# A change to a kernel

A Trainium2 kernel in raw Bass for eight cores. Each change is traced through the code before it is run; then its result is given, and at the end why.

## The inputs

From the reference program:

~~~python
kernel_name = 'mk_macaron_d1_jaxref_1024_ad44dd'
def setup_inputs(seed: int = 0):
    np.random.seed(seed)
    _w = jnp.asarray
    def _L0_attn_setup():
        import jax, jax.numpy as jnp
        import numpy as np
        EMBED_DIM = 1024
        NUM_HEADS = 16
        D_K = EMBED_DIM // NUM_HEADS
        MAX_LEN = 1024
        BATCH = 4
        SEQ = 1024
        key = jax.random.key(seed)
        ks = jax.random.split(key, 6)
        s = 1.0 / np.sqrt(EMBED_DIM)
        return {'x': jax.random.normal(ks[0], (BATCH, SEQ, EMBED_DIM), jnp.float32), 'Wq': jax.random.normal(ks[1], (EMBED_DIM, EMBED_DIM), jnp.float32) * s, 'bq': jnp.zeros((EMBED_DIM,), jnp.float32), 'Wk': jax.random.normal(ks[2], (EMBED_DIM, EMBED_DIM), jnp.float32) * s, 'bk': jnp.zeros((EMBED_DIM,), jnp.float32), 'Wv': jax.random.normal(ks[3], (EMBED_DIM, EMBED_DIM), jnp.float32) * s, 'bv': jnp.zeros((EMBED_DIM,), jnp.float32), 'Wo': jax.random.normal(ks[4], (EMBED_DIM, EMBED_DIM), jnp.float32) * s, 'bo': jnp.zeros((EMBED_DIM,), jnp.float32), 'rel_table': jax.random.normal(ks[5], (2 * MAX_LEN - 1, D_K), jnp.float32)}
    _L0_attn_in = _L0_attn_setup()
    def _L0_ffn_setup():
        import jax, jax.numpy as jnp
        import numpy as np
        DM = 1024
        NEXPERTS = 32
        EXPERTSETS = 4
        EXPERTSIZE = 32
        BATCH, SEQ = (4, 2048)
        key = jax.random.key(seed)
        k0, k1, k2, k3 = jax.random.split(key, 4)
        scale = 0.02
        x = jax.random.normal(k0, (BATCH, SEQ, DM), jnp.float32)
        controller = jax.random.normal(k1, (DM, NEXPERTS, EXPERTSETS), jnp.float32) * scale
        f1 = jax.random.normal(k2, (DM, NEXPERTS, EXPERTSETS, EXPERTSIZE), jnp.float32) * scale
        bias = jnp.zeros((NEXPERTS, EXPERTSETS, EXPERTSIZE), jnp.float32)
        f2 = jax.random.normal(k3, (NEXPERTS, EXPERTSETS, EXPERTSIZE, DM), jnp.float32) * scale
        return {'x': x, 'controller': controller, 'f1': f1, 'bias': bias, 'f2': f2}
    _L0_ffn_in = _L0_ffn_setup()
    _d = {
        "L0_attn_x": _L0_attn_in["x"],
        "L0_attn_Wq": _L0_attn_in["Wq"],
        "L0_attn_bq": _L0_attn_in["bq"],
        "L0_attn_Wk": _L0_attn_in["Wk"],
        "L0_attn_bk": _L0_attn_in["bk"],
        "L0_attn_Wv": _L0_attn_in["Wv"],
        "L0_attn_bv": _L0_attn_in["bv"],
        "L0_attn_Wo": _L0_attn_in["Wo"],
        "L0_attn_bo": _L0_attn_in["bo"],
        "L0_attn_rel_table": _L0_attn_in["rel_table"],
        "L0_ffn_controller": _L0_ffn_in["controller"],
        "L0_ffn_f1": _L0_ffn_in["f1"],
        "L0_ffn_bias": _L0_ffn_in["bias"],
        "L0_ffn_f2": _L0_ffn_in["f2"],
    }
    _x0 = _d["L0_attn_x"]
    _d["L0_attn_x"] = jax.random.normal(jax.random.fold_in(jax.random.key(seed), 1), (8, 2048, 1024), dtype=_x0.dtype)
    del _x0
    return _d
~~~

## The kernel

This version passes the check below. Parts that the changes do not touch are left out, as marked.

~~~python
import numpy as np
from contextlib import ExitStack
import concourse.bass as bass
import concourse.mybir as mybir
from concourse.bass_utils import run_bass_kernel_spmd
from concourse.ap import AP
F32 = mybir.dt.float32
AF = mybir.ActivationFunctionType
ALU = mybir.AluOpType
AX = mybir.AxisListType
S = 2048
DM = 1024
NPAIR = 8
NT = 16
NES = 128
TG = 32
FF = 32
NG = 64
QW = 2175
SCRW = 52736
DO_FFN1 = True
DO_ATTN = True
DO_FFN2 = True
DBG = ""
class Bld:
    ENGS = ("sync", "gpsimd", "tensor", "vector", "scalar")
    def __init__(self, nc, stack):
        self.nc = nc
        self.stack = stack
        self.th = {e: [] for e in self.ENGS}
        self.sems = {}
        self.cnt = {}
    def sem(self, name):
        self.sems[name] = self.stack.enter_context(self.nc.semaphore(name))
        self.cnt[name] = 0
    def wait(self, eng, semname, val):
        if val is None or val <= 0:
            return
        s = self.sems[semname]
        self.th[eng].append(lambda e, s=s, v=val: e.wait_ge(s, v))
    def op(self, eng, fn, inc=None, n=1):
        if inc is None:
            self.th[eng].append(fn)
            return None
        self.cnt[inc] += n
        s = self.sems[inc]
        self.th[eng].append(lambda e, fn=fn, s=s, n=n: fn(e).then_inc(s, n))
        return self.cnt[inc]
    def dma(self, eng, out, in_, inc):
        return self.op(eng, lambda e, o=out, i=in_: e.dma_start(out=o, in_=i),
                       inc=inc, n=16)
def build_nc():
    nc = bass.Bass("TRN2", target_bir_lowering=False)
    x = nc.dram_tensor("x", [S, DM], F32, kind="ExternalInput").ap()
    wqt = nc.dram_tensor("wqt", [DM, DM], F32, kind="ExternalInput").ap()
    wkt = nc.dram_tensor("wkt", [DM, DM], F32, kind="ExternalInput").ap()
    wvt = nc.dram_tensor("wvt", [DM, DM], F32, kind="ExternalInput").ap()
    wot = nc.dram_tensor("wot", [DM, DM], F32, kind="ExternalInput").ap()
    bqs = nc.dram_tensor("bqs", [128, 8], F32, kind="ExternalInput").ap()
    bks = nc.dram_tensor("bks", [128, 8], F32, kind="ExternalInput").ap()
    bvrep = nc.dram_tensor("bvrep", [128, DM], F32, kind="ExternalInput").ap()
    borep = nc.dram_tensor("borep", [128, DM], F32, kind="ExternalInput").ap()
    gttd = nc.dram_tensor("gttd", [128, 2047], F32, kind="ExternalInput").ap()
    ctrlc = nc.dram_tensor("ctrlc", [128, 1024], F32, kind="ExternalInput").ap()
    f1r = nc.dram_tensor("f1r", [DM, NES * FF], F32, kind="ExternalInput").ap()
    f1b = nc.dram_tensor("f1b", [1, NES * FF], F32, kind="ExternalInput").ap()
    f1brep = nc.dram_tensor("f1brep", [32, NES * FF], F32, kind="ExternalInput").ap()
    f2r = nc.dram_tensor("f2r", [NES * FF, DM], F32, kind="ExternalInput").ap()
    identh = nc.dram_tensor("identh", [128, 128], F32, kind="ExternalInput").ap()
    tie4h = nc.dram_tensor("tie4h", [128, 128], F32, kind="ExternalInput").ap()
    out = nc.dram_tensor("out", [S, DM], F32, kind="ExternalOutput").ap()
    xs1 = nc.dram_tensor("xs1", [S, DM], F32).ap()
    xs2 = nc.dram_tensor("xs2", [S, DM], F32).ap()
    aofm = nc.dram_tensor("aofm", [DM, S], F32).ap()
    qsl = nc.dram_tensor("qsl", [3 * 256, QW], F32).ap()
    zdr = nc.dram_tensor("zdr", [4, 128], F32).ap()
    itb = nc.dram_tensor("itb", [NES * NG, DM], F32).ap()
    hsc = nc.dram_tensor("hsc", [S, DM], F32).ap()
    with ExitStack() as stack:
        SCR = stack.enter_context(nc.sbuf_tensor("SCR", [128, SCRW], F32))
        IDENT = stack.enter_context(nc.sbuf_tensor("IDENT", [128, 128], F32))
        TIE4 = stack.enter_context(nc.sbuf_tensor("TIE4", [128, 128], F32))
        EPS = stack.enter_context(nc.sbuf_tensor("EPS", [128, 1], F32))
        PS = stack.enter_context(nc.psum_tensor("PS", [128, 4096], F32))
        P0 = PS[:, 0:2560]
        P1 = PS[:, 2560:3584]
        P2 = PS[:, 3584:4096]
        b = Bld(nc, stack)
        for s_ in ("ld", "sx", "so", "fla", "flb", "fba", "fbb", "fbc", "fbd",
                   "gm", "qwa", "qwb", "qwc", "gra", "grb", "grc",
                   "iwa", "iwb", "rha", "rhb", "xta", "xtb", "aow",
                   "hw", "hr", "lxa", "lxb", "lxc", "lxd",
                   "rga", "rgb", "rgc", "rgd", "rhc", "rhd",
                   "xsa", "xsb", "wka", "wva", "wqa", "aox", "sp",
                   "zwa", "zwb", "zra", "zrb",
                   "pe", "ac", "ve"):
            b.sem(s_)
        DMA_SEMS = ("ld", "sx", "so", "fla", "flb", "fba", "fbb", "fbc", "fbd",
                    "qwa", "qwb", "qwc",
                    "gra", "grb", "grc", "iwa", "iwb", "rha", "rhb",
                    "xta", "xtb", "aow", "hw", "hr", "lxa", "lxb", "lxc", "lxd",
                    "rga", "rgb", "rgc", "rgd", "rhc", "rhd",
                    "xsa", "xsb", "wka", "wva", "wqa", "aox", "sp",
                    "zwa", "zwb", "zra", "zrb")
        def barrier(eng):
            for s_ in DMA_SEMS + ("gm", "pe", "ac", "ve"):
                b.wait(eng, s_, b.cnt[s_])
        def scr(lo, hi, p0=0, p1=128):
            return SCR[p0:p1, lo:hi]
        GTT = 0
        CT = 4096
        BVR = 5120
        BOR = 6144
        BQ = 7168
        BK = 7176
        STT = 7184
        ONES = 7264
        SMALL = 7280
        XA = 7296
        HBASE = XA + 16384
        TAIL = HBASE + 16384
        assert TAIL + 8448 <= SCRW
        b.dma("sync", SCR[:, CT:CT + 1024], ctrlc[:, :], "ld")
        b.dma("sync", SCR[:, BVR:BVR + 1024], bvrep[:, :], "ld")
        b.dma("sync", SCR[:, BOR:BOR + 1024], borep[:, :], "ld")
        b.dma("sync", SCR[:, BQ:BQ + 8], bqs[:, :], "ld")
        b.dma("sync", SCR[:, BK:BK + 8], bks[:, :], "ld")
        b.dma("sync", IDENT[:, :], identh[:, :], "ld")
        b.dma("sync", TIE4[:, :], tie4h[:, :], "ld")
        consts_ld = b.cnt["ld"]
        b.op("gpsimd", lambda e: e.memset(EPS[:, :], 1e-5), inc="gm", n=1)
        b.op("gpsimd", lambda e: e.memset(scr(ONES, ONES + 64, 0, 1), 1.0),
             inc="gm", n=1)
        consts_gp = b.cnt["gm"]
        def emit_ln(src_hbm, mode):
            barrier("sync")
            LXS = ("lxa", "lxb", "lxc", "lxd")
            lx_ld = []
            for ch in range(4):
                src_ap = AP(src_hbm.tensor, src_hbm.offset + 512 * DM * ch,
                            [[DM, 128], [128 * DM, 4], [1, DM]])
                lx_ld.append(b.dma("sync",
                                   AP(SCR[:, :].tensor, XA + 4096 * ch,
                                      [[SCRW, 128], [DM, 4], [1, DM]]),
                                   src_ap, LXS[ch]))
            vsum = 0
            for ch in range(4):
                b.wait("vector", LXS[ch], lx_ld[ch])
                vsum = b.op("vector",
                            lambda e, ch=ch: e.reduce_sum(
                                scr(STT + 4 * ch, STT + 4 * ch + 4),
                                AP(SCR[:, :].tensor, XA + 4096 * ch,
                                   [[SCRW, 128], [DM, 4], [1, DM]]),
                                axis=AX.X),
# ... lines 155 to 165 left out
            vmean = b.op("vector",
                         lambda e: e.tensor_scalar(
                             scr(STT + 32, STT + 48), scr(STT, STT + 16),
                             1.0 / DM, None, ALU.mult),
                         inc="ve")
            b.wait("vector", "ve", vmean)
            vmsq = b.op("vector",
                        lambda e: e.tensor_tensor(
                            scr(SMALL, SMALL + 16), scr(STT + 32, STT + 48),
                            scr(STT + 32, STT + 48), ALU.mult),
                        inc="ve")
            b.wait("vector", "ac", acs)
            b.wait("vector", "ve", vmsq)
            vvar = b.op("vector",
                        lambda e: e.scalar_tensor_tensor(
                            scr(STT + 48, STT + 64), scr(STT + 16, STT + 32),
                            1.0 / DM, scr(SMALL, SMALL + 16),
                            ALU.mult, ALU.subtract),
                        inc="ve")
            b.wait("scalar", "ve", vvar)
            b.wait("scalar", "gm", consts_gp)
            a1 = b.op("scalar",
                      lambda e: e.activation(scr(SMALL, SMALL + 16),
                                             scr(STT + 48, STT + 64),
                                             AF.Ln, bias=EPS[:, 0:1], scale=1.0),
                      inc="ac")
            b.wait("scalar", "ac", a1)
            a2 = b.op("scalar",
                      lambda e: e.activation(scr(STT + 64, STT + 80),
                                             scr(SMALL, SMALL + 16),
                                             AF.Exp, scale=-0.5),
                      inc="ac")
            b.wait("vector", "ac", a2)
# ... lines 199 to 244 left out
        def emit_ffn(src_hbm, dst_hbm, h_ve):
            PRMP = XA + 0
            HFM = XA + 8192
            STG = XA + 8192
            INT = XA + 9216
            ITS = XA + 9728
# ... lines 251 to 255 left out
            XT = XA + 10240
            DS = HBASE + 8192
# ... lines 258 to 366 left out
            def load_f2(j):
                if j >= len(es_seq):
                    return
                slot = j % 4
                b.wait("sync", "pe", f2_rd[slot])
                f2_ld[slot] = b.dma(
                    "sync", scr(F2S[slot], F2S[slot] + 1024, 0, 32),
                    f2r[32 * es_seq[j]:32 * es_seq[j] + 32, :], F2SEM[slot])
# ... lines 375 to 380 left out
            NPK = len(es0_seq)
# ... lines 382 to 411 left out
            for gh in range(2):
                for grp in range(2):
# ... lines 414 to 537 left out
                    def emit_tail(st):
# ... lines 539 to 560 left out
                        for e4 in range(4):
# ... lines 562 to 596 left out
                            ac_hist[f2_idx] = acv
                            b.wait("gpsimd", "ac", acv)
                            gp_prev_it[its2] = b.dma(
                                "gpsimd",
# ... lines 601 to 620 left out
            b.wait("sync", "ve", b.cnt["ve"])
            b.wait("gpsimd", "pe", b.cnt["pe"])
            b.wait("gpsimd", "ve", b.cnt["ve"])
            b.wait("scalar", "pe", b.cnt["pe"])
            b.wait("scalar", "ve", b.cnt["ve"])
            b.wait("tensor", "ve", b.cnt["ve"])
            RHSS = (RHS2, RHS2 + 4096, DS, DS + 4096)
            RSEM_S = ("rha", "rhb", "rhc", "rhd")
            RSEM_G = ("rga", "rgb", "rgc", "rgd")
            def load_rhs(t):
                slot = t % 4
                lasts = [0, 0]
                for a in range(4):
                    g = 4 * t + a
                    src = AP(itb.tensor, g * DM, [[NG * DM, 128], [1, DM]])
                    eng = "sync" if a % 2 == 0 else "gpsimd"
                    sem = RSEM_S[slot] if a % 2 == 0 else RSEM_G[slot]
                    lasts[a % 2] = b.dma(eng,
                                         SCR[:, RHSS[slot] + 1024 * a:
                                             RHSS[slot] + 1024 * (a + 1)],
                                         src, sem)
                return lasts
            def load_xt(t, slot):
                return b.dma("scalar",
                             SCR[:, XT + 1024 * slot:XT + 1024 * (slot + 1)],
                             src_hbm[128 * t:128 * (t + 1), :],
                             "xsa" if slot == 0 else "xsb")
            pre_rhs = [load_rhs(0), load_rhs(1), load_rhs(2)]
            pre_xt = [load_xt(0, 0)]
# ... lines 650 to 653 left out
            for t in range(NT):
                if t + 3 < NT:
                    if t >= 1:
                        b.wait("sync", "pe", pesc_hist[t - 1])
                        b.wait("gpsimd", "pe", pesc_hist[t - 1])
                    pre_rhs.append(load_rhs(t + 3))
                if t + 1 < NT:
# ... lines 661 to 680 left out
                b.wait("vector", "pe", pesc_hist[t])
                b.wait("vector", "xsa" if t % 2 == 0 else "xsb", pre_xt[t])
                vres_hist[t] = b.op("vector",
                                    lambda e, t=t: e.scalar_tensor_tensor(
                                        SCR[:, XT + 1024 * (t % 2):
                                            XT + 1024 * (t % 2) + 1024],
                                        P1[:, 0:1024], 0.5,
                                        SCR[:, XT + 1024 * (t % 2):
                                            XT + 1024 * (t % 2) + 1024],
                                        ALU.mult, ALU.add),
                                    inc="ve")
                b.wait("sync", "ve", vres_hist[t])
                if t >= 1:
                    b.wait("sync", "so", st_hist[t - 1])
                st_last = b.dma("sync", dst_hbm[128 * t:128 * (t + 1), :],
                                SCR[:, XT + 1024 * (t % 2):
                                    XT + 1024 * (t % 2) + 1024], "so")
                st_hist[t] = st_last
            return st_last
        def emit_attn(src_hbm, dst_hbm, hfm_ve):
            NEG = -3.0e38
            GT, AOT, BO2 = 0, 2048, 0
            PT = (3072, 4096)
            WQ, WK, WV = 6144, 46208, 47232
            SR = (XA, XA + 4096, XA + 8192)
            QT = XA + 12288
            KT = (TAIL + 2048, XA + 14336)
            VT = (TAIL + 4096, TAIL)
            QS = (TAIL + 8192, TAIL + 9472, TAIL + 10752)
            WO = TAIL + 2048
            AOF = HBASE
            XT = SR[2]
            MX, NM, ZZ, BQS = STT, STT + 16, STT + 32, STT + 48
            RZ = (TAIL + 12032, TAIL + 12160)
            NIT = 16 * NPAIR
            BK_Q, BK_C, BK_T, BK_PV, BK_PJ = 0, 1024, 2048, 3072, 3584
            def ap(off, dims, p0=0, np_=128):
                return AP(SCR[:, :].tensor, p0 * SCRW + off, [[SCRW, np_]] + dims)
            def pap(off, dims, p0=0, np_=128):
                return AP(PS[:, :].tensor, PS[:, :].offset + p0 * 4096 + off,
                          [[4096, np_]] + dims)
            def wt(eng, *toks):
                for t in toks:
                    if t is not None:
                        b.wait(eng, t[0], t[1])
            SEM = {"tensor": "pe", "scalar": "ac", "vector": "ve", "gpsimd": "gm"}
            def do(eng, fn, sig=True):
                if not sig:
                    b.op(eng, fn)
                    return None
                return (SEM[eng], b.op(eng, fn, inc=SEM[eng]))
            def dma(eng, out, in_, sem):
                return (sem, b.dma(eng, out, in_, sem))
            def mm(out, lhsT, rhs, start, stop, sig=False, tr=False):
                if tr:
                    return do("tensor", lambda e: e.matmul(
                        out, lhsT, rhs, start=start, stop=stop,
                        is_transpose=True), sig)
                return do("tensor", lambda e: e.matmul(
                    out, lhsT, rhs, start=start, stop=stop), sig)
            before = [(s_, b.cnt[s_]) for s_ in ("pe", "ac", "ve", "gm")]
            wt("tensor", ("ve", hfm_ve))
            wt("scalar", ("ve", hfm_ve), ("pe", b.cnt["pe"]))
            wt("vector", ("pe", b.cnt["pe"]))
            wt("gpsimd", *before)
            wt("sync", *before)
            def load_w(src, off, p, sem):
                return dma("sync", ap(off, [[128, 8], [1, 128]]),
                           AP(src.tensor, 128 * p,
                              [[DM, 128], [128 * DM, 8], [1, 128]]), sem)
            w_k = load_w(wkt, WK, 0, "wka")
            w_v = load_w(wvt, WV, 0, "wva")
            w_q = load_w(wqt, WQ, 0, "wqa")
            gt_ld = dma("sync", ap(GT, [[1, 2047]]), gttd[:, :], "ld")
            wt("vector", ("ld", b.cnt["ld"]))
            bq_tok = do("vector", lambda e: e.tensor_scalar(
                scr(BQS, BQS + 8), scr(BQ, BQ + 8), 0.125, None, ALU.mult))
            wt("scalar", bq_tok)
            state = {"pj": None, "q": [None] * 4, "k": [None, None],
                     "v": [None, None], "wk": w_k, "wv": w_v, "wq": w_q}
            def proj_qk_piece(p, dst, woff, bof, scale, wtok, nb, part):
                if part == 0:
                    wt("tensor", wtok, state["pj"])
                tok = None
                for m in (2 * part, 2 * part + 1):
                    tok = mm(PS[:, BK_PJ:BK_PJ + 512],
                             ap(woff + 128 * m, [[1, 128]]),
                             ap(HBASE + 2048 * m + 512 * nb, [[1, 512]]),
                             m == 0, m == 7, sig=(m == 7))
                if part < 3:
                    return None
                wt("scalar", tok)
                state["pj"] = do("scalar", lambda e: e.activation(
                    ap(dst + 512 * nb, [[1, 512]]), PS[:, BK_PJ:BK_PJ + 512],
                    AF.Identity, bias=scr(bof + p, bof + p + 1), scale=scale))
                return tok
            def proj_v_piece(p, c):
                wt("tensor", state["wv"] if c == 0 else None, state["pj"])
                tok = None
                for m in range(8):
                    tok = mm(PS[:, BK_PJ:BK_PJ + 128],
                             ap(HBASE + 2048 * m + 128 * c, [[1, 128]]),
                             ap(WV + 128 * m, [[1, 128]]),
                             m == 0, m == 7, sig=(m == 7))
                wt("vector", tok)
                state["pj"] = do("vector", lambda e: e.tensor_tensor(
                    ap(VT[p % 2] + 128 * c, [[1, 128]]),
                    PS[:, BK_PJ:BK_PJ + 128],
                    ap(BVR + 128 * p, [[1, 128]]), ALU.add))
                return tok
            def pieces_k(p):
                for nb in range(4):
                    for part in range(4):
                        def piece(nb=nb, part=part):
                            tok = proj_qk_piece(p, KT[p % 2], WK, BK, 1.0,
                                                state["wk"], nb, part)
                            if tok:
                                state["k"][p % 2] = state["pj"]
                            if tok and nb == 3 and p + 1 < NPAIR:
                                wt("sync", tok)
                                state["wk"] = load_w(wkt, WK, p + 1, "wka")
                        yield piece
            def pieces_v(p):
                for c in range(NT):
                    def piece(c=c):
                        tok = proj_v_piece(p, c)
                        state["v"][p % 2] = state["pj"]
                        if c == NT - 1 and p + 1 < NPAIR:
                            wt("sync", tok)
                            state["wv"] = load_w(wvt, WV, p + 1, "wva")
                    yield piece
            def pieces_q(p, nbs):
                for nb in nbs:
                    for part in range(4):
                        def piece(nb=nb, part=part):
                            tok = proj_qk_piece(p, QT, WQ, BQS, 0.125, state["wq"],
                                                nb, part)
                            if tok:
                                state["q"][nb] = state["pj"]
                            if tok and nb == 3 and p + 1 < NPAIR:
                                wt("sync", tok)
                                state["wq"] = load_w(wqt, WQ, p + 1, "wqa")
                        yield piece
            def window(q):
                if q <= 7:
                    return 0, 1151 + 128 * q, 896 - 128 * q
                return 128 * q - 896, 3071 - 128 * q, 0
# ... lines 828 to 848 left out
            QSSEM = ("qwa", "qwb", "qwc")
            def emit_qr(n, ci):
                p, q = n // 16, n % 16
                ch = qr_chunks(q)
                if ci >= len(ch):
                    return
                o, wd, g, special = ch[ci]
                wt("tensor", state["q"][q // 4], qr_free[0], gt_ld)
                tok = None
                for h in range(2):
                    tok = mm(pap(BK_Q + 512 * h, [[1, wd]]),
                             ap(QT + 128 * q, [[1, 128]], 64 * h, 64),
                             ap(GT + g, [[1, wd]], 64 * h, 64),
                             True, True, sig=(h == 1))
                slot = nqs[0] % 3
                nqs[0] += 1
                fill_first = special and q >= 8
                base = QS[slot] + (128 if fill_first else 0)
                wt("scalar", tok, qs_free[slot])
                ev = do("scalar", lambda e: e.activation(
                    ap(base, [[640, 2], [1, wd]]),
                    pap(BK_Q, [[512, 2], [1, wd]]), AF.Copy, scale=1.0))
                if special:
                    col = 0 if fill_first else wd - 1
                    fo = QS[slot] if fill_first else QS[slot] + wd
                    ev = do("scalar", lambda e: e.activation(
                        ap(fo, [[640, 2], [1, 128]]),
                        pap(BK_Q + col, [[512, 2], [0, 128]]),
                        AF.Copy, scale=1.0))
                qr_free[0] = ev
                od, wdd = o, wd
                if special:
                    wdd = wd + 128
                    od = o - 128 if fill_first else o
                wt("sync", ev)
                if n >= 3 and ci == 0:
                    wt("sync", rd_tok[n - 3])
                qs_free[slot] = dma(
                    "sync",
                    AP(qsl.tensor, (n % 3) * 256 * QW + od,
                       [[QW, 128], [128 * QW, 2], [1, wdd]]),
                    ap(QS[slot], [[640, 2], [1, wdd]]), QSSEM[slot])
                wr_tok.setdefault(n, []).append(qs_free[slot])
            def band(q):
                lo = max(0, 128 * (q - 8))
                hi = min(S, 128 * (q + 9))
                return lo, hi
            RDSEM = ("gra", "grb", "grc")
            def emit_rd(n):
                q = n % 16
                lo, hi = band(q)
                wt("gpsimd", *wr_tok[n])
                if n >= 3:
                    wt("gpsimd", t_done[n - 3])
                rd_tok[n] = dma(
                    "gpsimd",
                    ap(SR[n % 3] + lo, [[2048, 2], [1, hi - lo]]),
                    AP(qsl.tensor, (n % 3) * 256 * QW + 127 + lo,
                       [[QW - 1, 128], [128 * QW, 2], [1, hi - lo]]),
                    RDSEM[n % 3])
            c_free = [None, None]
            sc_tok = {}
            def sr(n, off, dims, h=None):
                if h is None:
                    return ap(SR[n % 3] + off, [[2048, 2]] + dims)
                return ap(SR[n % 3] + 2048 * h + off, dims)
            def emit_content(n, step):
                p, q = n // 16, n % 16
                c = 3 - step if q <= 7 else step
                wt("tensor", state["q"][q // 4], state["k"][p % 2], c_free[0])
                for h in range(2):
                    tok = mm(PS[:, BK_C + 512 * h:BK_C + 512 * (h + 1)],
                             ap(QT + 128 * q, [[1, 128]], 64 * h, 64),
                             ap(KT[p % 2] + 512 * c, [[1, 512]], 64 * h, 64),
                             True, True, sig=(h == 1))
                lo, hi = band(q)
                j0, j1 = 512 * c, 512 * (c + 1)
                parts = []
                if j0 < lo:
                    parts.append((j0, min(j1, lo), lo))
                if j1 > hi:
                    parts.append((max(j0, hi), j1, hi - 1))
                if max(j0, lo) < min(j1, hi):
                    parts.append((max(j0, lo), min(j1, hi), None))
                wt("vector", tok, rd_tok[n])
                add = None
                for (a0, a1, cc) in parts:
                    far = sc_tok.get(n)
                    if cc is None and far is not None and a0 <= far[0] < a1:
                        wt("vector", far[1])
                    w = a1 - a0
                    in1 = (sr(n, a0, [[1, w]]) if cc is None
                           else sr(n, cc, [[0, w]]))
                    add = do("vector", lambda e, a0=a0, w=w, in1=in1:
                             e.tensor_tensor(
                                 sr(n, a0, [[1, w]]),
                                 pap(BK_C + a0 - j0, [[512, 2], [1, w]]),
                                 in1, ALU.add))
                    if cc is not None:
                        sc_tok[n] = (cc, add)
                c_free[0] = add
                wt("vector", add)
                return do("vector", lambda e: e.reduce_max(
                    ap(MX + 8 * (n % 2) + step, [[4, 2]]),
                    sr(n, j0, [[1, 512]]), axis=AX.X))
            p_tok = {}
            zr_tok = {}
            zw_tok = {}
            def emit_softmax(n, red):
                wt("vector", red)
                nm = NM + 2 * (n % 2)
                red = do("vector", lambda e: e.tensor_reduce(
                    ap(nm, [[1, 2]]),
                    ap(MX + 8 * (n % 2), [[4, 2], [1, 4]]),
                    axis=AX.X, op=ALU.max, negate=True))
                wt("scalar", red)
                zc = ZZ + 4 * (n % 2)
                for h in range(2):
                    p_tok[(n, h)] = do("scalar", lambda e, h=h: e.activation(
                        sr(n, 0, [[1, 2048]], h), sr(n, 0, [[1, 2048]], h),
                        AF.Exp, bias=scr(nm + h, nm + h + 1), scale=1.0,
                        accum_out=scr(zc + h, zc + h + 1)))
            def emit_recip(n):
                zc = ZZ + 4 * (n % 2)
                wt("vector", p_tok[(n, 1)], zw_tok.get(n - 2))
                r = do("vector", lambda e: e.reciprocal(
                    scr(zc + 2, zc + 4), scr(zc, zc + 2)))
                wt("sync", r, zr_tok.get(n - 2))
                for h in range(2):
                    zw_tok[n] = dma(
                        "sync", AP(zdr.tensor, 256 * (n % 2) + 128 * h,
                                   [[1, 128], [1, 1]]),
                        scr(zc + 2 + h, zc + 3 + h),
                        "zwa" if n % 2 == 0 else "zwb")
                wt("gpsimd", zw_tok[n], ao_done.get(n - 2))
                for h in range(2):
                    zr_tok[n] = dma(
                        "gpsimd", ap(RZ[n % 2], [[1, 128]], 64 * h, 64),
                        AP(zdr.tensor, 256 * (n % 2) + 128 * h,
                           [[0, 64], [1, 128]]),
                        "zra" if n % 2 == 0 else "zrb")
            t_free = [None]
            pt_free = [None, None]
            pt_tok = {}
            def emit_t(n, g):
                wt("tensor", t_free[0])
                tok = None
                for h in range(2):
                    wt("tensor", p_tok[(n, h)])
                    for k in range(4):
                        tok = mm(PS[:, BK_T + 512 * h + 128 * k:
                                    BK_T + 512 * h + 128 * (k + 1)],
                                 sr(n, 512 * g + 128 * k, [[1, 128]], h),
                                 IDENT[:, :], True, True,
                                 sig=(h == 1 and k == 3), tr=True)
                t_done[n] = tok
                slot = g % 2
                eng = "vector" if g % 2 == 0 else "scalar"
                wt(eng, tok, pt_free[slot])
                if eng == "vector":
                    t_free[0] = do("vector", lambda e: e.tensor_copy(
                        ap(PT[slot], [[1, 1024]]), PS[:, BK_T:BK_T + 1024]))
                else:
                    t_free[0] = do("scalar", lambda e: e.activation(
                        ap(PT[slot], [[1, 1024]]), PS[:, BK_T:BK_T + 1024],
                        AF.Copy, scale=1.0))
                pt_tok[(n, g)] = t_free[0]
            pv_free = [None]
            ao_tok = [None, None]
            ao_done = {}
            last_ao = [None]
            def emit_pv(n, g):
                p, q = n // 16, n % 16
                wt("tensor", pt_tok[(n, g)], state["v"][p % 2])
                if g == 0:
                    wt("tensor", pv_free[0])
                tok = None
                for k in range(4):
                    kc = 4 * g + k
                    for h in range(2):
                        tok = mm(pap(BK_PV, [[1, 128]], 64 * h, 64),
                                 ap(VT[p % 2] + 128 * kc + 64 * h, [[1, 64]]),
                                 ap(PT[g % 2] + 512 * h + 128 * k, [[1, 128]]),
                                 kc == 0, kc == 15,
                                 sig=(k == 3 and h == 1))
                pt_free[g % 2] = tok
                if g == 3:
                    slot = (n // 4) % 2
                    wt("vector", tok)
                    wt("vector", zr_tok[n])
                    if q % 4 == 0:
                        wt("vector", ao_tok[slot])
                    pv_free[0] = do("vector", lambda e: e.tensor_tensor(
                        ap(AOT + 512 * slot + 128 * (q % 4), [[1, 128]]),
                        PS[:, BK_PV:BK_PV + 128],
                        ap(RZ[n % 2], [[1, 128]]), ALU.mult))
                    ao_done[n] = pv_free[0]
                    if q % 4 == 3:
                        wt("gpsimd", pv_free[0])
                        ao_tok[slot] = dma(
                            "gpsimd",
                            AP(aofm.tensor, 128 * p * S + 512 * (q // 4),
                               [[S, 128], [1, 512]]),
                            ap(AOT + 512 * slot, [[1, 512]]),
                            "aow" if slot == 0 else "aox")
                        last_ao[0] = ao_tok[slot]
            for piece in [*pieces_k(0), *pieces_q(0, range(4)), *pieces_v(0)]:
                piece()
            for n in (0, 1):
                for ci in range(4):
                    emit_qr(n, ci)
                emit_rd(n)
            queue = []
            for n in range(NIT):
                p, q = n // 16, n % 16
                if q == 0:
                    queue = []
                    if p > 0:
                        queue += pieces_q(p, (3,))
                    if p + 1 < NPAIR:
                        queue += pieces_k(p + 1)
                        queue += pieces_v(p + 1)
                        queue += pieces_q(p + 1, range(3))
                    done = 0
                if n >= 1 and n + 1 < NIT:
                    emit_rd(n + 1)
                for c in range(4):
                    mx = emit_content(n, c)
                    if n + 2 < NIT:
                        emit_qr(n + 2, c)
                    if c == 3:
                        emit_softmax(n, mx)
                    if c == 1 and n >= 1:
                        emit_recip(n - 1)
                    target = max(-(-len(queue) * (4 * q + c + 1) // 64),
                                 min(len(queue), 4 * q + c + 1, 4))
                    while done < target:
                        queue[done]()
                        done += 1
                    if c == 0:
                        if n >= 2:
                            emit_pv(n - 2, 3)
                    elif n >= 1:
                        emit_pv(n - 1, c - 1)
                    if n >= 1:
                        emit_t(n - 1, c)
            emit_pv(NIT - 2, 3)
            emit_recip(NIT - 1)
            for g in range(4):
                emit_t(NIT - 1, g)
                emit_pv(NIT - 1, g)
            wt("sync", ("pe", b.cnt["pe"]), ("ac", b.cnt["ac"]),
               ("ve", b.cnt["ve"]), ao_tok[0], ao_tok[1], *qs_free)
            aof_ld = []
            wo_ld = None
            for m in range(8):
                wo_ld = dma("sync", ap(WO + 1024 * m, [[1, 1024]]),
                            wot[128 * m:128 * (m + 1), :], "sx")
            bo_ld = dma("sync", ap(BO2, [[1, 1024]]), borep[:, :], "ld")
            aof_ld = None
            for m in range(8):
                aof_ld = dma("sync", ap(AOF + 2048 * m, [[1, 2048]]),
                             aofm[128 * m:128 * (m + 1), :], "lxa")
            xt_ld = [None] * NT
            st_tok = [None] * NT
            XSEM = ("xta", "xtb")
            SSEM = ("so", "sp")
            for t in range(2):
                xt_ld[t] = dma("sync", ap(XT + 1024 * t, [[1, 1024]]),
                               src_hbm[128 * t:128 * (t + 1), :], XSEM[t])
            o_free = [None, None]
            wt("tensor", wo_ld, aof_ld, ("ve", b.cnt["ve"]), ("ac", b.cnt["ac"]))
            wt("vector", bo_ld)
            for t in range(NT):
                ob = 1024 * (t % 2)
                wt("tensor", o_free[t % 2])
                tok = None
                for nb in range(2):
                    for m in range(8):
                        tok = mm(PS[:, ob + 512 * nb:ob + 512 * (nb + 1)],
                                 ap(AOF + 2048 * m + 128 * t, [[1, 128]]),
                                 ap(WO + 1024 * m + 512 * nb, [[1, 512]]),
                                 m == 0, m == 7, sig=(nb == 1 and m == 7))
                xo = XT + 1024 * (t % 2)
                wt("vector", tok, xt_ld[t])
                o_free[t % 2] = do("vector", lambda e, xo=xo, ob=ob: e.tensor_tensor(
                    ap(xo, [[1, 1024]]), PS[:, ob:ob + 1024],
                    ap(xo, [[1, 1024]]), ALU.add))
                wt("vector", o_free[t % 2])
                y = do("vector", lambda e, xo=xo: e.tensor_tensor(
                    ap(xo, [[1, 1024]]), ap(xo, [[1, 1024]]),
                    ap(BO2, [[1, 1024]]), ALU.add))
# ... lines 1141 to 1149 left out
            c_ld = dma("sync", SCR[:, CT:CT + 1024], ctrlc[:, :], "ld")
            for eng in ("vector", "tensor"):
                wt(eng, c_ld)
            return st_tok[NT - 1]
        for eng in ("vector", "scalar", "tensor", "gpsimd"):
            b.wait(eng, "ld", consts_ld)
        cur = x
        if DBG in ("ln", "lnfm"):
            hv = emit_ln(x, "tok" if DBG == "ln" else "fm")
            barrier("sync")
            for t in range(NT):
# ... lines 1161 to 1163 left out
            b.wait("sync", "so", b.cnt["so"])
            emit_block_end = True
        else:
            emit_block_end = False
        if not emit_block_end and DO_FFN1:
            hv = emit_ln(x, "tok")
            emit_ffn(x, xs1, hv)
            cur = xs1
        if not emit_block_end and DO_ATTN:
            hv = emit_ln(cur, "fm")
            emit_attn(cur, xs2 if DO_FFN2 else out, hv)
            cur = xs2 if DO_FFN2 else None
        if not emit_block_end and DO_FFN2:
            hv = emit_ln(cur if cur is not None else x, "tok")
            emit_ffn(cur, out, hv)
        if (not emit_block_end and DBG == "" and DO_FFN1
                and not DO_ATTN and not DO_FFN2):
            barrier("sync")
            for t in range(NT):
# ... lines 1183 to 1188 left out
        b.wait("sync", "so", b.cnt["so"])
        b.wait("sync", "sp", b.cnt["sp"])
        with nc.Block() as block:
            @block.sync
            def _(sync):
                for f in b.th["sync"]:
                    f(sync)
            @block.gpsimd
            def _(gpsimd):
                for f in b.th["gpsimd"]:
                    f(gpsimd)
            @block.tensor
            def _(tensor):
                for f in b.th["tensor"]:
                    f(tensor)
            @block.vector
            def _(vector):
                for f in b.th["vector"]:
                    f(vector)
            @block.scalar
            def _(scalar):
                for f in b.th["scalar"]:
                    f(scalar)
    return nc
def _host_prep(inputs):
# ... lines 1214 to 1233 left out
    g["tie4h"] = np.broadcast_to(np.tile(tie, 4), (128, 128))
# ... lines 1235 to 1237 left out
def kernel(**inputs):
    xfull = np.ascontiguousarray(np.asarray(inputs["L0_attn_x"], dtype=np.float32))
    shards = [np.ascontiguousarray(xfull[i]) for i in range(8)]
    shared = _host_prep(inputs)
    nc = build_nc()
    in_maps = [dict(shared, x=shards[i]) for i in range(8)]
    res = run_bass_kernel_spmd(nc, in_maps, core_ids=list(range(8)))
    outs = [np.asarray(r["out"]) for r in res.results]
    return np.stack(outs, axis=0).astype(np.float32)
~~~

## The check

Each version is built for the chip and then run in the instruction-level simulator with its race detector on. The run must end, and the outputs must be finite and agree with the reference within bounds. A version can fail by a data race, a semaphore race, a deadlock, NaN or inf, wrong values, a read of memory that it has not written, or a refusal by the build. The simulator fills memory that was never written with NaN and refuses most reads of bytes that still belong to an earlier tile.

## Change 1, to the kernel above

~~~diff
--- before.py
+++ after.py
@@ -73,7 +73,6 @@
     xs2 = nc.dram_tensor("xs2", [S, DM], F32).ap()
     aofm = nc.dram_tensor("aofm", [DM, S], F32).ap()
     qsl = nc.dram_tensor("qsl", [3 * 256, QW], F32).ap()
-    zdr = nc.dram_tensor("zdr", [4, 128], F32).ap()
     itb = nc.dram_tensor("itb", [NES * NG, DM], F32).ap()
     hsc = nc.dram_tensor("hsc", [S, DM], F32).ap()
     with ExitStack() as stack:
@@ -92,7 +91,6 @@
                    "hw", "hr", "lxa", "lxb", "lxc", "lxd",
                    "rga", "rgb", "rgc", "rgd", "rhc", "rhd",
                    "xsa", "xsb", "wka", "wva", "wqa", "aox", "sp",
-                   "zwa", "zwb", "zra", "zrb",
                    "pe", "ac", "ve"):
             b.sem(s_)
         DMA_SEMS = ("ld", "sx", "so", "fla", "flb", "fba", "fbb", "fbc", "fbd",
@@ -100,8 +98,7 @@
                     "gra", "grb", "grc", "iwa", "iwb", "rha", "rhb",
                     "xta", "xtb", "aow", "hw", "hr", "lxa", "lxb", "lxc", "lxd",
                     "rga", "rgb", "rgc", "rgd", "rhc", "rhd",
-                    "xsa", "xsb", "wka", "wva", "wqa", "aox", "sp",
-                    "zwa", "zwb", "zra", "zrb")
+                    "xsa", "xsb", "wka", "wva", "wqa", "aox", "sp")
         def barrier(eng):
             for s_ in DMA_SEMS + ("gm", "pe", "ac", "ve"):
                 b.wait(eng, s_, b.cnt[s_])
@@ -711,7 +708,7 @@
             AOF = HBASE
             XT = SR[2]
             MX, NM, ZZ, BQS = STT, STT + 16, STT + 32, STT + 48
-            RZ = (TAIL + 12032, TAIL + 12160)
+            RZ = TAIL + 12032
             NIT = 16 * NPAIR
             BK_Q, BK_C, BK_T, BK_PV, BK_PJ = 0, 1024, 2048, 3072, 3584
             def ap(off, dims, p0=0, np_=128):
@@ -952,8 +949,9 @@
                     ap(MX + 8 * (n % 2) + step, [[4, 2]]),
                     sr(n, j0, [[1, 512]]), axis=AX.X))
             p_tok = {}
-            zr_tok = {}
-            zw_tok = {}
+            z_tok = {}
+            rz_tok = [None]
+            pv_free = [None]
             def emit_softmax(n, red):
                 wt("vector", red)
                 nm = NM + 2 * (n % 2)
@@ -970,23 +968,19 @@
                         accum_out=scr(zc + h, zc + h + 1)))
             def emit_recip(n):
                 zc = ZZ + 4 * (n % 2)
-                wt("vector", p_tok[(n, 1)], zw_tok.get(n - 2))
-                r = do("vector", lambda e: e.reciprocal(
+                wt("vector", p_tok[(n, 1)])
+                z_tok[n] = do("vector", lambda e: e.reciprocal(
                     scr(zc + 2, zc + 4), scr(zc, zc + 2)))
-                wt("sync", r, zr_tok.get(n - 2))
-                for h in range(2):
-                    zw_tok[n] = dma(
-                        "sync", AP(zdr.tensor, 256 * (n % 2) + 128 * h,
-                                   [[1, 128], [1, 1]]),
-                        scr(zc + 2 + h, zc + 3 + h),
-                        "zwa" if n % 2 == 0 else "zwb")
-                wt("gpsimd", zw_tok[n], ao_done.get(n - 2))
-                for h in range(2):
-                    zr_tok[n] = dma(
-                        "gpsimd", ap(RZ[n % 2], [[1, 128]], 64 * h, 64),
-                        AP(zdr.tensor, 256 * (n % 2) + 128 * h,
-                           [[0, 64], [1, 128]]),
-                        "zra" if n % 2 == 0 else "zrb")
+            def emit_rz(n):
+                zc = ZZ + 4 * (n % 2)
+                wt("tensor", z_tok[n], pv_free[0], rz_tok[0])
+                tok = mm(PS[:, BK_PV + 128:BK_PV + 256],
+                         ap(zc + 2, [[1, 2], [0, 64]]), IDENT[:, :],
+                         True, True, sig=True, tr=True)
+                wt("scalar", tok, pv_free[0])
+                rz_tok[0] = do("scalar", lambda e: e.activation(
+                    ap(RZ, [[1, 128]]), PS[:, BK_PV + 128:BK_PV + 256],
+                    AF.Copy, scale=1.0))
             t_free = [None]
             pt_free = [None, None]
             pt_tok = {}
@@ -1003,7 +997,7 @@
                                  sig=(h == 1 and k == 3), tr=True)
                 t_done[n] = tok
                 slot = g % 2
-                eng = "vector" if g % 2 == 0 else "scalar"
+                eng = "vector" if g in (0, 3) else "scalar"
                 wt(eng, tok, pt_free[slot])
                 if eng == "vector":
                     t_free[0] = do("vector", lambda e: e.tensor_copy(
@@ -1013,15 +1007,13 @@
                         ap(PT[slot], [[1, 1024]]), PS[:, BK_T:BK_T + 1024],
                         AF.Copy, scale=1.0))
                 pt_tok[(n, g)] = t_free[0]
-            pv_free = [None]
             ao_tok = [None, None]
-            ao_done = {}
             last_ao = [None]
             def emit_pv(n, g):
                 p, q = n // 16, n % 16
                 wt("tensor", pt_tok[(n, g)], state["v"][p % 2])
                 if g == 0:
-                    wt("tensor", pv_free[0])
+                    emit_rz(n)
                 tok = None
                 for k in range(4):
                     kc = 4 * g + k
@@ -1035,14 +1027,13 @@
                 if g == 3:
                     slot = (n // 4) % 2
                     wt("vector", tok)
-                    wt("vector", zr_tok[n])
+                    wt("vector", rz_tok[0])
                     if q % 4 == 0:
                         wt("vector", ao_tok[slot])
                     pv_free[0] = do("vector", lambda e: e.tensor_tensor(
                         ap(AOT + 512 * slot + 128 * (q % 4), [[1, 128]]),
                         PS[:, BK_PV:BK_PV + 128],
-                        ap(RZ[n % 2], [[1, 128]]), ALU.mult))
-                    ao_done[n] = pv_free[0]
+                        ap(RZ, [[1, 128]]), ALU.mult))
                     if q % 4 == 3:
                         wt("gpsimd", pv_free[0])
                         ao_tok[slot] = dma(
@@ -1078,7 +1069,7 @@
                         emit_qr(n + 2, c)
                     if c == 3:
                         emit_softmax(n, mx)
-                    if c == 1 and n >= 1:
+                    if c == 0 and n >= 1:
                         emit_recip(n - 1)
                     target = max(-(-len(queue) * (4 * q + c + 1) // 64),
                                  min(len(queue), 4 * q + c + 1, 4))
~~~

### Trace

1. The diff, in its order.
- `zdr` goes, together with semaphores `zwa`, `zwb`, `zra`, `zrb`, from both the creation list and `DMA_SEMS`.
- `RZ` becomes one 128-float buffer at TAIL+12032, where there were two.
- New names: `z_tok`, `rz_tok`, and an earlier `pv_free`.
- `emit_recip` keeps only the reciprocal. The four DMAs and the waits on `zw_tok`, `zr_tok` and `ao_done` go.
- `emit_rz` is new: a PE transpose into PS columns BK_PV+128..BK_PV+256, then a ScalarE copy to RZ.
- `emit_t`: the evacuation of g=3 moves from ScalarE to VectorE, still into PT[1].
- `emit_pv`: g==0 calls `emit_rz(n)`; g==3 waits on `rz_tok[0]` and reads `RZ`.
- `emit_recip(n - 1)` moves from c==1 to c==0.

2. Removed names. In the printed code, `zdr`, the four z semaphores, `zw_tok`, `zr_tok` and `ao_done` were used only in `emit_recip` and `emit_pv`, and all those uses are gone. `barrier` iterates over the shortened tuple, so no lookup of a missing name follows. `pv_free = [None]` is now created once, before both users. SBUF shrinks in use, not in allocation.

3. Values of the transpose. The stationary operand is `ap(zc + 2, [[1, 2], [0, 64]])`: 128 partitions by 2*64 = 128 columns, column m holding z of head m//64. With IDENT moving, out[m, i] = z[i, m//64]. PV puts head h at partitions 64h..64h+63 with query i along columns. The multiply therefore pairs each row with its own head's reciprocal. The operand order matches `emit_t`, which also has data as lhsT and IDENT as rhs. It is fp32 into fp32 PSUM, so the 2-byte slot effect does not arise. The zero step lies in a free dim, while dim 0 steps exactly one row, SCRW. The Trainium skill does not forbid a zero step there. Shapes are legal on what is printed.

4. Is z written before it is read? For n=0, `emit_recip(0)` is emitted at iteration 1, c=0. It waits `p_tok[(0, 1)]`, the second Exp, and ScalarE's earlier Exp is signalled on the same counter before it. `emit_pv(0, 0)` follows at c=1, and `wt("tensor", z_tok[n], ...)` covers the read. For n=127, `emit_recip(NIT - 1)` comes before the last g loop. Both ends hold.

5. With the DMA waits gone, can z be overwritten early? Reciprocal n writes zc+2..zc+4 of slot n%2; the last reader is the transpose of n-2. Take n=5: the reciprocal is emitted at iteration 6, c=0. The transpose of 3 is emitted at iteration 4, c=1. VectorE waits the last PE token of `emit_pv(3, 3)` at iteration 5, c=0, and PE's matmuls complete in order, so the transpose is done. Exp 5 writes zc..zc+1 after a VectorE reduction queued behind reciprocal 3, which itself waits on nothing later; the reductions' `ve` increments come in order. Closed by `wt("vector", tok)` in the g==3 arm.

6. Single RZ. The copy for n waits `wt("scalar", tok, pv_free[0])`, and pv_free[0] is then the multiply of n-1, since `emit_pv(n-1, 3)` precedes `emit_pv(n, 0)` (iteration n+1, c=0 then c=1). The multiply of n waits `rz_tok[0]`, which is still n's token, because the next `emit_rz` comes after it. In the tail, `emit_pv(126, 3)` precedes `emit_pv(127, 0)`. One buffer suffices.

7. PT[1] with mixed engines. g=1 is ScalarE, g=3 is VectorE. The write at g=3 waits `pt_free[1]`, set by `emit_pv(n, 1)` one round earlier, and that PE read waited on ScalarE's write. The next g=1 waits `pt_free[1]` from `emit_pv(n, 3)`, emitted at c=0. PT[0] alternates VectorE at g=0 and ScalarE at g=2 through `pt_free[0]` likewise. Banks 4 and 5 are rewritten only after `wt("tensor", t_free[0])`. This hunk stands.

8. Cycle? Every new wait names a token already produced in emission order: z_tok at c=0 before its use at c=1, rz_tok in an earlier call. The reciprocal's earlier place makes VectorE wait for Exp n-1, queued on ScalarE in the previous iteration. Emission order is a valid execution order, so no deadlock. The counters `pe`, `ac` and `ve` are each raised by one engine in order, so no count is ambiguous.

9. Accumulation bits. BK_PV = 3072 floats, byte 12288, is the start of bank 6 (2 KiB each); columns 3072..3583 are all bank 6. The transpose at 3200..3327 has start=True and clears bits on all four quadrants of bank 6. Is a PV group open then? `emit_rz(n)` runs at g==0, after kc=15 of n-1 and before kc=0 of n, so none is. PV's own start at kc=0 clears bits again but not data, so the reciprocal row stays in place. Values survive by bytes.

10. Who touches bank 6 concurrently? The PE order for n=0 is: transpose into 3200..3327 with a signal, then at once eight matmuls `mm(pap(BK_PV, [[1, 128]], 64 * h, 64), ...)` into 3072..3199. ScalarE, on the transpose token, reads `PS[:, BK_PV + 128:BK_PV + 256]`. Does PE wait for that read before kc=0? After `emit_rz(n)` the code goes to `tok = None` and straight into the k loop. The waits `pt_tok[(n, g)]` and `state["v"]` stand before `emit_rz`. The only `rz_tok[0]` wait on PE is inside `emit_rz`, where it holds the previous n's token.

11. Could another wait close it indirectly? pt_tok[(n, 0)] is VectorE's copy, made before the transpose. The next PE wait after these matmuls is in `emit_t(n, 1)`, on t_free and p_tok, again earlier work. So at every n from 0 to 127, the ScalarE read of bank 6, partitions 0..127, and the PE writes of bank 6, partitions 0..63 and 64..127, are unordered. The columns are disjoint, but the Trainium skill's page on PSUM says that TensorE writing and ScalarE reading one bank and quadrant together collide even at disjoint columns, and that guarding must be by bank. VectorE's multiply reads bank 6 after `rz_tok[0]` and the PV token, so that pair is ordered.

12. Does old printed attention code share a bank this way? Bank 7 waits state["pj"], banks 0 and 1 wait qr_free, 2 and 3 wait c_free, 4 and 5 wait t_free, 6 waits pv_free. The new read is the first in the attention to share a bank with unguarded PE writes. The parts left out (`emit_f1`, `emit_tail`, `_host_prep` and others) do not bear on it.

13. Weighing. The arithmetic, buffer reuse and token order hold. The one fault is the missing order between ScalarE's copy from bank 6 and the PV matmuls into bank 6, present at the first n and on every schedule as an unordered pair. Byte overlap is absent, so a checker that looked only at bytes would pass it; one that counts bank conflicts should report it. The forecast is a bank conflict reported as a data race.

Verdict before the run: it fails with a data race (chance of passing: 35 in 100).

### Result

The version was refused by the build.

~~~text
AssertionError: matmul: the stationary operand (lhsT) lowers to [[52736, 128], [1, 2], [0, 64]], which must be a [K, M] pattern with exactly one free dimension (got 3 dims including the partition dim); slice or rearrange lhsT so its free dims merge (the compiler back end: "RHS AP can only have one free dimension")
  line 1191, in build_nc: @block.tensor
  line 1194, in _: f(tensor)
  line 47, in <lambda>: self.th[eng].append(lambda e, fn=fn, s=s, n=n: fn(e).then_inc(s, n))
  line 733, in <lambda>: return do("tensor", lambda e: e.matmul(
~~~

## Trying a fix

The message rejects the stationary operand of a TensorE matmul: `[52736, 128]` is the partition dim (SCRW and 128 rows), and `[1, 2], [0, 64]` are two free dims where one is allowed. Only `ap(zc + 2, [[1, 2], [0, 64]])` in the new `emit_rz` has that shape. Its steps cannot merge, since 64 copies of one word are followed by a move of one word. Step 3 called the shape legal. To keep the single transpose, the repair must supply 128 reciprocals in one free dim. VectorE can spread them while it computes them, into the bytes that the second RZ buffer gave up, so the single transpose keeps the form used in `emit_t`. The other printed `lhsT` operands have one free dim. The missing order of steps 10 and 11 also needs mending: PE must wait for ScalarE's copy before the PV matmuls write bank 6.

~~~diff
--- before.py
+++ after.py
@@ -710,4 +710,5 @@
             MX, NM, ZZ, BQS = STT, STT + 16, STT + 32, STT + 48
             RZ = TAIL + 12032
+            ZB = TAIL + 12160
             NIT = 16 * NPAIR
             BK_Q, BK_C, BK_T, BK_PV, BK_PJ = 0, 1024, 2048, 3072, 3584
@@ -971,10 +972,9 @@
                 wt("vector", p_tok[(n, 1)])
                 z_tok[n] = do("vector", lambda e: e.reciprocal(
-                    scr(zc + 2, zc + 4), scr(zc, zc + 2)))
+                    ap(ZB, [[64, 2], [1, 64]]), ap(zc, [[1, 2], [0, 64]])))
             def emit_rz(n):
-                zc = ZZ + 4 * (n % 2)
                 wt("tensor", z_tok[n], pv_free[0], rz_tok[0])
                 tok = mm(PS[:, BK_PV + 128:BK_PV + 256],
-                         ap(zc + 2, [[1, 2], [0, 64]]), IDENT[:, :],
+                         ap(ZB, [[1, 128]]), IDENT[:, :],
                          True, True, sig=True, tr=True)
                 wt("scalar", tok, pv_free[0])
@@ -982,4 +982,5 @@
                     ap(RZ, [[1, 128]]), PS[:, BK_PV + 128:BK_PV + 256],
                     AF.Copy, scale=1.0))
+                wt("tensor", rz_tok[0])
             t_free = [None]
             pt_free = [None, None]
~~~

The transpose now takes 128 contiguous columns, and the bank 6 read ends before kc=0. The new risk is reuse of the single ZB: reciprocal n follows VectorE's wait in `emit_t(n - 1, 3)` for a PE token later than transpose n-1, so it is ordered. ZB ends at 52352, below SCRW. The new PE wait names a copy that needs only earlier work, so no cycle forms. A build limit on the broadcast reciprocal remains possible, but a pass is likely. Chance of passing: 88 in 100.

The patched version passed the check.

The run confirms that the build takes the one-free-dim operand and the broadcast reciprocal, and that the check finds no fault; the patched version was not run on a chip. The patch cures the operand fault. The added `wt("tensor", rz_tok[0])` was not tested alone. It gives up the overlap of ScalarE's copy with the PV matmuls, and the reciprocal loses its two output slots. The same wait could stand after the `emit_rz(n)` call in `emit_pv`.

## Why change 1 failed

The rule comes from the message, which quotes the compiler back end: a stationary operand has exactly one free dimension. Two free dims pass only if they merge, and for that the outer step would have to equal 64 times the inner step, 64*0 = 0, where it is 1. A right product of the counts does not help.

Before the change the reciprocals reached the other partitions by DMA through `zdr`, so no printed matmul took a broadcast operand.

Beside it stands the bank rule, which no run tested alone: by the Trainium skill's page on PSUM, a TensorE write and a ScalarE read of one bank and quadrant must be ordered, even at disjoint columns.

On a chip. The build refuses this version, so no program exists and nothing reaches a chip.

The trace in hindsight. Step 3 went wrong. It counted 128 columns, took the zero step as allowed, and closed with "Shapes are legal on what is printed". It tested the step value and never whether the two free dims form one. Every other printed lhsT of `mm` has a single free pair, such as `ap(QT + 128 * q, [[1, 128]], 64 * h, 64)` or `sr(n, 512 * g + 128 * k, [[1, 128]], h)`. That contrast marked the new operand as an untested form, though the printed code does not state the limit.

Steps 10 and 11 named a second fault, which the printed lines support. The build stopped before the failing version could run, so no result confirms it, and the patched version passed with the wait already in place. Step 13 is wrong to call the missing order "the one fault" and to forecast a data race: the operand is a fault too, and the build stops on it first.

To carry over. When a change gives a matmul or PE transpose a broadcast or multi-dim stationary operand, check that its free dims merge into a single step and count, as well as checking that their product is right.
